# A change to a kernel

A Trainium2 kernel in raw Bass. Each change is traced through the code before it is run; then its result is given, and at the end why.

## The inputs

From the reference program:

~~~python
kernel_name = 'mk_decoder_postln_d1_seqx_r4_b80d73'
~~~

The reference program's inputs, by name, type and shape:

~~~text
x: float32 [2, 1024, 256]
ctx_1024: float32 [2, 64, 256]
mask_BxS2_ik0: int32 [2, 64]
L0_attn_qkv_w: float32 [768, 256]
L0_attn_qkv_b: float32 [768]
L0_attn_out_w: float32 [256, 256]
L0_attn_out_b: float32 [256]
L0_xattn_Wq: float32 [256, 256]
L0_xattn_Wk: float32 [256, 256]
L0_xattn_Wv: float32 [256, 256]
L0_xattn_Wo: float32 [256, 256]
L0_ffn_router_w: float32 [256, 16]
L0_ffn_router_b: float32 [16]
L0_ffn_w1: float32 [16, 256, 512]
L0_ffn_b1: float32 [16, 512]
L0_ffn_w2: float32 [16, 512, 256]
L0_ffn_b2: float32 [16, 256]
~~~

## The kernel

This version passes the check below. Parts that the changes do not touch are left out, as marked.

~~~python
from contextlib import ExitStack
import concourse.bass as bass
from concourse import mybir
from concourse.alu_op_type import AluOpType as ALU
F32 = mybir.dt.float32
F32R = mybir.dt.float32r
I32 = mybir.dt.int32
U32 = mybir.dt.uint32
ACT = mybir.ActivationFunctionType
AX = mybir.AxisListType
ds = bass.ds
P = 128
B, S, D = 2, 1024, 256
KD = D // P
NT = B * S // P
TPB = S // P
HEADS, DK, SK = 16, 16, 64
HPC = P // DK
HALF = P // 2
HPT = HPC // 2
PAIRS = HEADS // 2
# ... lines 22 to 24 left out
E, K, I = 16, 4, 512
KI = I // P
CAP = B * S
SLOT = 256
# ... lines 29 to 31 left out
HOME = D + E
TOKENS = B * S
LEAST = (TOKENS * K) // SLOT
PAIRS_LEAST = LEAST // 2
PAIRS_MOST = (LEAST + E) // 2
# ... lines 37 to 43 stand in the diff
PAD = 8 - K
KEEP_OK, BV_OK, AL_OK, WVO_OK, VO_OK, TURNED_OK, KT_OK, SETUP_DVE = 2, 4, 5, 6, 8, 15, 17, 18
RAMP = 4
UNROLLED = 8
BIAS = 2
# ... lines 49 to 52 left out
def done(t):
    return t + 1 + BIAS
def tile_of(k):
    return 1 - k if isinstance(k, int) and k < 2 else k
def is_causal(t):
    return isinstance(t, int) and B <= t < 2 * B
def freed(t):
    return t + 1
# ... lines 61 to 68 left out
def pipeline(eng, n, stages, ramp=None, ramp_steps=0, ending=None, unrolled=0, written=0, drain=True):
    depth = max(skew for skew, _ in stages)
    first = max(depth + depth % 2 + 2, unrolled)
    pairs = (n - first - written) // 2
    def static(t):
        for skew, fn in ramp if t < ramp_steps else ending if ending and t > n else stages:
            if 0 <= t - skew < n:
                fn(t - skew, (t - skew) % 2, (t - skew) // 2)
    for t in range(first):
        static(t)
    if pairs > 0:
        with eng.Fori(first // 2, first // 2 + pairs) as i:
            for q in range(2):
                for skew, fn in stages:
                    par = (q - skew) % 2
                    half = (q - skew - par) // 2
                    fn(i * 2 + (q - skew), par, i + half)
    for t in range(first + 2 * max(pairs, 0), n + depth if drain else n + 1):
        static(t)
# ... lines 88 to 105 left out
def decoder_layer(nc, x, ctx, mask, qkv_w, qkv_b, out_w, out_b, wq, wk, wv, wo,
# ... lines 107 to 113 left out
    with ExitStack() as stack:
# ... lines 115 to 117 left out
        def count(name):
            s = sem(name)
            names.append(s)
            return s
        def sb(name, shape, dt=F32, where=stack):
            return where.enter_context(nc.sbuf_tensor(name, shape, dt))
        ps = stack.enter_context(nc.psum_tensor("ps", [P, 8, 512], F32))
# ... lines 125 to 136 left out
        mv = sb("mv", [P, 2, 2])
        ve = sb("ve", [P, 2])
# ... lines 139 to 157 left out
        def sbe(name, shape, dt=F32):
            return sb(name, shape, dt, early)
# ... lines 160 to 162 left out
        blk = sbe("blk", [P, HPC])
        mask_i = sbe("mask_i", [P, B, SK], I32)
        keep = sbe("keep", [P, B, SK])
        hide = sbe("hide", [P, B, SK])
        hide_r = sbe("hide_r", [P, B, KD * HPT, SK], F32R)
# ... lines 168 to 181 left out
        kb = sbe("kb", [P, B * KD, HPT, SK])
        vb = sbe("vb", [P, B, PAIRS, PAIR])
        heads_on = sbe("heads_on", [P, PAIR])
        prob = sbe("prob", [P, 2, S])
        nmax = sbe("nmax", [P, 2])
# ... lines 187 to 193 stand in the diff
        lmax = sbe("lmax", [P, 2])
        lexp = sbe("lexp", [P, 2, E])
        top = sbe("top", [P, 2, K])
        mx8 = sbe("mx8", [P, 2, 8 - K + 8])
        at8 = sbe("at8", [P, 2, 8])
# ... lines 199 to 205 left out
        n_qkv = sbs("n_qkv", [P, 3 * KD, D])
# ... lines 207 to 213 left out
        cT2 = sbs("cT2", [P, KD, B, 2, SK])
# ... lines 215 to 286 left out
        ld_out = sem("ld_out"); ld_qk = sem("ld_qk"); ld_v = sem("ld_v"); ld_wx = sem("ld_wx"); ld_c = sem("ld_c"); ld_zero = sem("ld_zero"); ld_b2 = sem("ld_b2"); ld_r = sem("ld_r")
        c_pool = sem("c_pool"); c_dve = sem("c_dve"); c_pe = sem("c_pe"); c_act = sem("c_act")
        passed = sem("passed")
        low_ok = sem("low_ok"); c_mm = sem("c_mm"); ident_0 = sem("ident_0"); ident_ok = sem("ident_ok"); mask_ok = sem("mask_ok"); kv_ok = sem("kv_ok"); z_ok = sem("z_ok")
        xT_ps = sem("xT_ps"); v_ps = sem("v_ps")
        vh = sem("vh"); vl = sem("vl"); xres = sem("xres"); xTh = sem("xTh"); xTl = sem("xTl")
        q_ps = count("q_ps"); qh = count("qh"); ql = count("ql"); s_ps = count("s_ps")
        mx = count("mx"); mxs = count("mxs"); ex = count("ex"); tp = count("tp"); pth = count("pth"); ptl = count("ptl")
        o_ps = count("o_ps"); ri = count("ri"); res = count("res"); bns = count("bns"); bna = count("bna")
# ... lines 296 to 302 stand in the diff
        x1a = count("x1a"); x1u = count("x1u"); lgb = count("lgb"); lmx = count("lmx")
        lex = count("lex"); l8 = count("l8"); lrest = count("lrest")
        lmk = count("lmk"); lws = count("lws"); lwi = count("lwi")
        pos_ps = count("pos_ps"); lcar = count("lcar"); lpm = count("lpm"); lat = count("lat")
        lidx = count("lidx")
# ... lines 308 to 310 left out
        f_w2 = [sem("f_w20"), sem("f_w21")]; lsh = count("lsh")
        w1h = count("w1h"); w1l = count("w1l"); w2h = count("w2h"); w2l = count("w2l")
        gt = count("gt"); gth = count("gth"); gtl = count("gtl"); hps = count("hps"); gel = count("gel")
        hh = count("hh"); hl = count("hl"); yps = count("yps"); yok = count("yok")
        st_y = [[sem(f"st_y{p}{c}") for c in range(2)] for p in range(2)]
        gel_part = sem("gel_part"); hh_part = sem("hh_part"); hl_part = sem("hl_part"); yok_part = sem("yok_part")
        hm = count("hm"); hmon = count("hmon"); hmrow = count("hmrow")
# ... lines 318 to 332 left out
        def store_tiles(q, half, src, a, size):
            q.dma_start(half[a * P:(a + size) * P, :].rearrange("(a p) d -> p a d", p=P), src[:, a:a + size, 0:D]).then_inc(ld_sum, 16)
        b1e = shT[0:EARLY_STEPS].rearrange("p a c -> p (a c)")
        block = stack.enter_context(nc.Block())
# ... lines 337 to 346 stand in the diff
            for n, w in enumerate((wq, wk, wv, wo)):
                sp.dma_start(n_x[:, n], w.rearrange("(k p) c -> p k c", p=P)).then_inc(ld_wx, 16)
            sp.dma_start(n_ctx[:], ctx.rearrange("b s d -> (b s) d")).then_inc(ld_wx, 16)
            sp.dma_start(rb[:], router_b.rearrange("(o e) -> o e", o=1).broadcast_to([P, E])).then_inc(ld_r, 16)
            for kc in range(KD):
                sp.dma_start(rw[:, kc], router_w[kc * P:(kc + 1) * P, :]).then_inc(ld_r, 16)
            for s in names:
                sp.sem_inc(s, BIAS)
            for s in (w1h, w1l, w2h, w2l, gtl, hh, hl, hmon):
                sp.sem_inc(s, EARLY_STEPS)
# ... lines 357 to 359 left out
            with sp.Fori(0, E * CAP // (4 * SLOT)) as i:
                sp.dma_start(xg_dram[ds(i * (4 * SLOT), 4 * SLOT), :].rearrange("(g p c) d -> p g c d", g=4, p=P),
                             zeros[:].unsqueeze(1).broadcast_to([P, 4, SLOT // P, RW])).then_inc(ld_zero, 16)
# ... lines 363 to 444 left out
        @block.gpsimd
        def _(pool):
            pool.memset(ident[:], 0.0).then_inc(ident_0, 1)
            pool.wait_ge(ident_0, 1)
# ... lines 449 to 455 stand in the diff
            pool.iota(thr_i[:], [[SLOT, CAP // SLOT]], base=1, channel_multiplier=0).then_inc(c_pool, 1)
            pool.iota(even_i[:], [[2, PAIRS_MOST]], base=0, channel_multiplier=0).then_inc(c_pool, 1)
            pool.iota(sid_i[:], [[1, 1]], base=-EARLY_STEPS, channel_multiplier=1).then_inc(c_pool, 1)
            pool.iota(sid1_i[:], [[1, EARLY_STEPS]], base=0, channel_multiplier=0).then_inc(c_pool, 1)
            pool.iota(column_i[:], [[1, P]], base=0, channel_multiplier=0).then_inc(c_pool, 1)
            pool.iota(tile0_i[:], [[P, NT]], base=0, channel_multiplier=0).then_inc(c_pool, 1)
            pool.memset(x_all[:, :, D:RW], 0.0).then_inc(c_pool, 1)
            pool.iota(home_i[:], [[P, NT]], base=0, channel_multiplier=1).then_inc(c_pool, 1)
# ... lines 464 to 466 left out
            pool.wait_ge(c_pool, 14)
            pool.affine_select(tri[:], tri[:], [[1, P]], ALU.is_gt, 0.0, base=0, channel_multiplier=-1).then_inc(c_pool, 1)
            pool.affine_select(blk[:], blk[:], [[-DK, HPC]], ALU.is_ge, 0.0, base=0, channel_multiplier=1).then_inc(c_pool, 1)
            pool.affine_select(trie[:], trie[:], [[1, E], [-1, E]], ALU.is_ge, 0.0, base=0, channel_multiplier=0).then_inc(c_pool, 1)
            pool.wait_ge(c_pool, 17)
            pool.affine_select(blk[:], blk[:], [[DK, HPC]], ALU.is_ge, 0.0, base=DK - 1, channel_multiplier=-1).then_inc(c_pool, 1)
            pool.tensor_copy(iota16[:], iota16i[:]).then_inc(c_pool, 1)
            pool.tensor_copy(thr[:], thr_i[:]).then_inc(c_pool, 1)
            pool.tensor_copy(even[:], even_i[:]).then_inc(c_pool, 1)
            pool.tensor_copy(sid[:], sid_i[:]).then_inc(c_pool, 1)
            pool.tensor_copy(sid1[:], sid1_i[:]).then_inc(c_pool, 1)
            pool.tensor_copy(column[:], column_i[:]).then_inc(c_pool, 1)
            pool.tensor_copy(tile0[:], tile0_i[:]).then_inc(c_pool, 1)
            pool.tensor_copy(x_all[:, :, HOME], home_i[:]).then_inc(c_pool, 1)
            pool.wait_ge(c_pool, 26)
            pool.tensor_scalar(taken[:, 1, 1], iota16[:], float(CAP), 1.0, ALU.mult, ALU.add).then_inc(c_pool, 1)
            pool.memset(zeros[:], 0.0).then_inc(c_pool, 1)
            pool.iota(spare_i[:], [[1, SLOT // P]], base=TOKENS, channel_multiplier=SLOT // P).then_inc(c_pool, 1)
            pool.memset(b2s[:], 0.0).then_inc(c_pool, 1)
            pool.wait_ge(c_pool, 30)
# ... lines 487 to 492 left out
            pool.tensor_scalar(hide[:], keep[:], -1.0, -HIDDEN / HALF, ALU.add, ALU.mult).then_inc(mask_ok, 1)
# ... lines 494 to 496 left out
            for b in range(B):
                pool.tensor_copy(hide_r[:, b], hide[:, b].unsqueeze(1).broadcast_to([P, KD * HPT, SK])).then_inc(mask_ok, 1)
            pool.wait_ge(c_dve, VO_OK)
            for t in range(NT // 2):
                pool.wait_ge(xT_ps, t + 1)
                pool.tensor_tensor(x_all[:, 2 * t:2 * t + 2, 0:D], x_all[:, 2 * t:2 * t + 2, 0:D], vo[:].unsqueeze(1).broadcast_to([P, 2, D]), ALU.add).then_inc(xres, 1)
            pool.wait_ge(c_dve, SETUP_DVE)
            kv = 0
            def kv_step(ins, kv):
                ins.then_inc(kv_ok, 1)
                pool.wait_ge(kv_ok, kv + 1)
                return kv + 1
            for b in range(B):
                for hc in range(KD):
                    for r in range(2):
                        rows = slice(r * HALF, (r + 1) * HALF)
                        kv = kv_step(pool.tensor_tensor(kb[rows, b * KD + hc], kt[rows, hc, b * SK:(b + 1) * SK].unsqueeze(1).broadcast_to([HALF, HPT, SK]),
                                                        blk[rows, r * HPT:(r + 1) * HPT].unsqueeze(2).broadcast_to([HALF, HPT, SK]), ALU.mult), kv)
                for a in range(2):
                    rows = slice(a * SK, (a + 1) * SK)
                    kv = kv_step(pool.tensor_copy(vb[rows, b, :, a * DK:(a + 1) * DK],
                                                  v_sb[rows, b].rearrange("p (g h d) -> p g h d", h=2, d=DK)[:, :, a]), kv)
# ... lines 519 to 524 stand in the diff
            def causal(t, p, k):
                if is_causal(t):
                    pool.wait_ge(first_ok, t - B + 1)
# ... lines 528 to 533 stand in the diff
                pool.indirect_dma_start(
                    out=xg_dram, out_offset=bass.IndirectOffsetOnAxis(ap=idx[:, t, r:r + 1], axis=0),
                    in_=x_all[:, p * TPB + tile_of(k)], in_offset=None).then_inc(sc_early if t < EARLY_TILES else sc_late, 16)
            def ready(t):
                pool.wait_ge(lidx, done(t))
                pool.wait_ge(lsh, done(t))
                pool.wait_ge(x2, done(t))
                pool.sem_inc(passed, 1)
# ... lines 542 to 566 left out
            def results(t, p, k):
# ... lines 568 to 574 left out
                pool.sem_inc(passed, 1)
                early = isinstance(t, int) and t < EARLY_STEPS
                for c in range(2):
                    pool.indirect_dma_start(
                        out=sums[p], out_offset=bass.IndirectOffsetOnAxis(ap=home_row1[:, t, c:c + 1] if early else home_row[:, p, c:c + 1], axis=0),
                        in_=yb1[:, t, c] if early else yb[:, p, c], in_offset=None, compute_op=ALU.add).then_inc(st_y[p][c], 16)
            def no_results(t, p, k):
                pass
            def results_halved(t, p, k):
# ... lines 584 to 586 left out
                for c in range(2):
# ... lines 588 to 591 left out
                    pool.sem_inc(passed, 1)
                    pool.indirect_dma_start(
                        out=sums[p], out_offset=bass.IndirectOffsetOnAxis(ap=home_row[:, p, c:c + 1], axis=0),
                        in_=yb[:, p, c], in_offset=None, compute_op=ALU.add).then_inc(st_y[p][c], 16)
# ... lines 596 to 598 left out
            for m in range(NT // 2):
# ... lines 600 to 602 left out
                pool.tensor_tensor(trstd[:, m % 2], tve[:, m % 2], mhalf[:].broadcast_to([P, 2]), ALU.pow).then_inc(erst, 1)
        @block.tensor
        def _(pe):
# ... lines 606 to 619 left out
            def values(t):
# ... lines 621 to 624 left out
                for a in range(2):
                    rows = slice((2 * t + a) * P, (2 * t + a + 1) * P)
# ... lines 627 to 635 left out
            def turn_context():
# ... lines 637 to 639 left out
                pe.wait_ge(c_pool, 1)
# ... lines 641 to 666 left out
            pe.wait_ge(ld_qk, 16)
            for kc in range(KD):
                for ko in range(KD):
                    mm = pe.matmul(ps[:, 6, kc * D:(kc + 1) * D], n_qkv[:, ko, kc * P:(kc + 1) * P],
                                   n_qkv[:, KD + ko], start=ko == 0, stop=ko == KD - 1)
# ... lines 672 to 675 left out
            for kc in range(KD):
                for ko in range(KD):
                    mm = pe.matmul(ps[:, 7, kc * D:(kc + 1) * D], n_qkv[:, 2 * KD + ko, kc * P:(kc + 1) * P],
# ... lines 679 to 684 left out
            for kc in range(KD):
                for ko in range(KD):
                    mm = pe.matmul(ps[:, 4, D + kc:D + kc + 1], n_qkv[:, KD + ko, kc * P:(kc + 1) * P],
# ... lines 688 to 736 left out
            pe.wait_ge(c_pool, POOL_SETUP)
            def turn_p(t, p, k):
                pe.wait_ge(ex, done(t))
                pe.wait_ge(ptl, freed(t) + 1)
                for kt in range(TPB):
                    mm = pe.transpose(ps[:, 4 + kt // 4, (kt % 4) * P:(kt % 4 + 1) * P],
                                      prob[:, p, kt * P:(kt + 1) * P], ident[:])
                mm.then_inc(tp, 1)
            def attend(t, p, k):
                pe.wait_ge(ptl, done(t))
                pe.wait_ge(pth, done(t))
                pe.wait_ge(x1c, freed(t))
# ... lines 749 to 756 left out
                pe.wait_ge(res, done(upto(t, 1)))
                for kc in range(KD):
                    mm = pe.transpose(ps[:, 7, D + kc * P:D + (kc + 1) * P], xs[:, p, kc * P:(kc + 1) * P], ident[:])
                mm.then_inc(t1, 1)
            def cquery(t, p, k):
                if not (isinstance(t, int) and t < 2):
                    cquery_of(t, p, k)
                if isinstance(t, int) and t == 2:
                    turn_x1(NT - 1, (NT - 1) % 2, (NT - 1) // 2)
            def cquery_of(t, p, k):
                pe.wait_ge(cqc, freed(t) + 1)
                bank = query_bank(t)
                for oc in range(KD):
                    for ic in range(KD):
                        mm = pe.matmul(ps[:, bank, oc * P:(oc + 1) * P], wqT[:, ic, oc * P:(oc + 1) * P],
                                       x1T[:, ic, ds(p * S + tile_of(k) * P, P)], start=ic == 0, stop=ic == KD - 1)
                mm.then_inc(cq_ps, 1)
            def cscores(t, p, k):
                if not (isinstance(t, int) and t < 2):
                    cscores_of(t, p, k)
            def cscores_of(t, p, k):
                pe.wait_ge(cqc, done(t))
# ... lines 779 to 785 stand in the diff
                for hc in range(KD):
                    for r in range(2):
                        rows = slice(r * HALF, (r + 1) * HALF)
                        mm = pe.matmul(ps[:, r, hc * D:(hc + 1) * D], cq[rows, p, hc], kb[rows, p * KD + hc].rearrange("p h k -> p (h k)"),
                                       start=False, stop=hc == KD - 1)
                mm.then_inc(cs_ps, 1)
            def cturn_p(t, p, k):
                pe.wait_ge(cex, done(t))
                pe.wait_ge(cpc, freed(t) + 1)
                for pair in range(PAIRS):
                    g = SCORED.index(pair)
                    mm = pe.transpose(ps[:, 2 + pair // PPC, (pair % PPC) * P:(pair % PPC + 1) * P],
                                      prob[:, p, g * P:(g + 1) * P], ident[:])
                    if pair == PPC - 1:
                        mm.then_inc(ctpa, 1)
                mm.then_inc(ctp, 1)
# ... lines 802 to 808 left out
            def cattend_first(t, p, k):
                pe.wait_ge(cpca, done(t))
                pe.wait_ge(co, freed(t) + 1)
                attended(0, p)
            def cattend_rest(t, p, k):
                pe.wait_ge(cpc, done(t))
                attended(1, p).then_inc(co_ps, 1)
# ... lines 816 to 820 left out
            def bias_sums(half):
                pe.wait_ge(sh_act, 2)
                for a in range(2):
                    for i in range(4):
                        rows = slice(2 * E * i, 2 * E * (i + 1))
# ... lines 826 to 828 left out
            def project(t, p, k):
                pe.wait_ge(co, done(t))
                if isinstance(t, int) and t == 0:
                    pe.wait_ge(x1c, done(NT - 1))
# ... lines 833 to 840 left out
            def positions(t, p, k):
# ... lines 842 to 855 left out
                    turn_x1(t, p, k)
                if isinstance(t, int) and t == NT - 3:
                    cquery_of(1, 1, 0)
                    cscores_of(0, 0, 0)
# ... lines 860 to 867 stand in the diff
                    pe.wait_ge(b1c, 1)
                else:
                    pe.wait_ge(gth, done(t - 1))
                for c in range(2):
                    for kc in range(KD):
                        mm = pe.transpose(ps[:, 4, kc * SLOT + c * P:kc * SLOT + (c + 1) * P],
                                          xg[:, p, c, kc * P:(kc + 1) * P], ident[:])
                mm.then_inc(gt, 1)
            def up_early(t, p, k, half):
                if half == 0:
# ... lines 878 to 884 stand in the diff
                        pe.wait_ge(gel, done(t - 2))
                for j in range(half * KI // 2, (half + 1) * KI // 2):
                    for kc in range(KD):
                        mm = pe.matmul(ps[:, 2 * p + half, (j % 2) * SLOT:(j % 2 + 1) * SLOT], w1f[:, p, kc, j * P:(j + 1) * P], gT1[:, p, kc],
# ... lines 889 to 922 left out
            at(cturn_p, NT - 1)
            at(turn_early, 0)
            at(up_early, 0, 0)
            at(positions, NT - 3)
            at(project, NT - 2)
            at(cattend_first, NT - 1)
            at(turn_early, 1)
            at(cattend_rest, NT - 1)
            at(up_early, 0, 1)
            at(up_early, 1, 0)
            at(positions, NT - 2)
            at(project, NT - 1)
# ... lines 935 to 937 left out
            at(positions, NT - 1)
# ... lines 939 to 1025 left out
        def _(act):
# ... lines 1027 to 1029 left out
            act.dma_start(bo[:], out_b.rearrange("(o d) -> o d", o=1).broadcast_to([P, D])).then_inc(ld_c, 16)
            act.dma_start(mask_i[:].rearrange("p b k -> p (b k)"),
                          mask.rearrange("b k -> (b k)").rearrange("(o n) -> o n", o=1).broadcast_to([P, B * SK])).then_inc(ld_c, 16)
# ... lines 1033 to 1047 left out
            def q_high_of(t, p, k):
                act.wait_ge(q_ps, done(k))
                act.wait_ge(s_ps, freed(t) + 1)
                for jc in range(KD):
                    ins = act.activation(q_h[:, jc].rearrange("p a c -> p (a c)"), ps[:, 6, jc * 2 * P:(jc + 1) * 2 * P], ACT.Identity,
                                         bias=u[:, jc:jc + 1])
                ins.then_inc(qh, 1)
# ... lines 1055 to 1072 left out
            def exps(t, p, k):
# ... lines 1074 to 1077 left out
                act.activation(prob[:, p], ps[:, score_bank(t, p):score_bank(t, p) + 2].rearrange("p b c -> p (b c)"), ACT.Exp,
                               bias=nmaxs[:, p:p + 1], scale=1.0 / 16.0, accum_out=rsum[:, p:p + 1]).then_inc(ex, 1)
            def x1_turned(t, p, k):
                act.wait_ge(t1, done(t))
                act.activation(x1T[:, :, ds(t * P, P)], ps[:, 7, D:2 * D].rearrange("p (k c) -> p k c", c=P),
                               ACT.Copy).then_inc(x1c, 1)
# ... lines 1084 to 1092 left out
            def p_out(t, p, k):
                act.wait_ge(ctpa, done(t))
                act.wait_ge(co_ps, freed(t) + 1)
                act.activation(cpT[:, 0:PAIRS // 2].rearrange("p k c -> p (k c)"), ps[:, 2], ACT.Copy).then_inc(cpca, 1)
                act.wait_ge(ctp, done(t))
                act.activation(cpT[:, PAIRS // 2:PAIRS].rearrange("p k c -> p (k c)"), ps[:, 3], ACT.Copy).then_inc(cpc, 1)
            def cexps(t, p, k):
# ... lines 1100 to 1107 stand in the diff
            def neg_max(t, p, k):
                act.wait_ge(l8, done(t))
                act.activation(lmax[:, p:p + 1], mx8[:, p, PAD:PAD + 1], ACT.Copy, scale=-1.0).then_inc(lmx, 1)
            def pack_shares(half):
                act.wait_ge(lsh, done(half * (NT // 2) + NT // 2 - 1))
                for a in range(2):
                    ins = act.activation(shares[:, half, a].rearrange("p (b j e) -> p b j e", b=B, e=2 * E),
                                         x_all[:].rearrange("p (b h j a) c -> p b h j a c", b=B, h=2, a=2)[:, :, half, :, a, D:RW], ACT.Copy)
                ins.then_inc(sh_in, 1)
# ... lines 1117 to 1119 left out
            def rexps(t, p, k):
                act.wait_ge(lmx, done(t))
                act.wait_ge(lsh, freed(t))
                act.activation(lexp[:, p], lg[:, p, 0:E], ACT.Exp, bias=lmax[:, p:p + 1]).then_inc(lex, 1)
            def top_sum(t, p, k):
                act.wait_ge(lwi, freed(t))
                act.activation(top[:, p], mx8[:, p, PAD:PAD + K], ACT.Exp, bias=lmax[:, p:p + 1], accum_out=wsum[:, p:p + 1]).then_inc(lws, 1)
# ... lines 1127 to 1137 left out
            pipeline(act, NT, [(2, p_high), (4, last_x1_turned), (0, q_high), (1, last_exps)])
            pipeline(act, NT, [(4, neg_max), (4, rexps), (4, top_sum), (2, p_out), (1, cexps), (2, x1_again), (0, q_out)],
                     ramp=[(4, neg_max), (4, rexps), (4, top_sum), (2, p_out), (0, q_out), (1, cexps), (2, x1_again)], ramp_steps=RAMP,
                     unrolled=UNROLLED, drain=False)
# ... lines 1142 to 1145 left out
            def gelus_early(t, p, k):
                act.wait_ge(hps, done(t))
                act.wait_ge(yps, freed(t))
                for j in range(KI):
                    ins = act.activation(hf[:, p, j], ps[:, 2 * p + j // 2, (j % 2) * SLOT:(j % 2 + 1) * SLOT],
                                         ACT.Gelu, bias=b1s1[:, j, t:t + 1])
                ins.then_inc(gel, 1)
            def y_early(t, p, k):
# ... lines 1154 to 1156 left out
                for c in range(2):
                    ins = act.activation(yb1[:, t, c], ps[:, 5, c * D:(c + 1) * D], ACT.Copy, scale=home1[:, t, c, ds(expert, 1)])
                ins.then_inc(yok, 1)
# ... lines 1160 to 1190 left out
            def y_out(t, p, k):
# ... lines 1192 to 1197 left out
                act.sem_inc(passed, 1)
                for c in range(2):
                    ins = act.activation(yb[:, p, c], ps[:, 6 + p, c * D:(c + 1) * D], ACT.Copy, scale=home_on[:, p, c, ds(expert, 1)])
                ins.then_inc(yok, 1)
            def y_out_halved(t, p, k):
# ... lines 1203 to 1207 left out
                act.sem_inc(passed, 1)
                for c in range(2):
                    act.activation(yb[:, p, c], ps[:, 6 + p, c * D:(c + 1) * D], ACT.Copy,
                                   scale=home_on[:, p, c, ds(expert, 1)]).then_inc(yok_part if c == 0 else yok, 1)
# ... lines 1212 to 1221 left out
            def gelus(t, p, k):
# ... lines 1223 to 1227 left out
                for j in range(KI):
                    ins = act.activation(hf[:, p, j], ps[:, 2 + 2 * p + j // 2, (j % 2) * SLOT:(j % 2 + 1) * SLOT],
                                         ACT.Gelu, bias=b1s[:, j, ds(t, 1)])
                ins.then_inc(gel, 1)
# ... lines 1232 to 1235 left out
            def gelus_halved(t, p, k):
# ... lines 1237 to 1240 left out
                for half in range(2):
                    js = slice(half * KI // 2, (half + 1) * KI // 2)
                    for j in range(js.start, js.stop):
                        ins = act.activation(hf[:, p, j], ps[:, 2 + 2 * p + j // 2, (j % 2) * SLOT:(j % 2 + 1) * SLOT],
                                             ACT.Gelu, bias=b1s[:, j, ds(t, 1)])
                    ins.then_inc(gel_part, 1)
# ... lines 1247 to 1250 left out
            def y_split(t, p, k):
# ... lines 1252 to 1254 left out
                for c in range(2):
                    act.activation(y_h[:, c], ps[:, 6 + p, c * D:(c + 1) * D], ACT.Copy, scale=home_on[:, p, c, ds(expert, 1)]).then_inc(yhh, 1)
# ... lines 1257 to 1261 left out
            for m in range(NT // 2):
                act.wait_ge(shift_ok, m + 1)
                for a in range(2):
                    act.activation(ot[:, 2 * m + a], ps[:, m, a * D:(a + 1) * D], ACT.Identity,
                                   bias=shift[:, m % 2, a:a + 1], scale=trstd[:, m % 2, a:a + 1]).then_inc(eo, 1)
        @block.vector
        def _(dve):
            n = [0]
            def step(ins):
                n[0] += 1
                ins.then_inc(c_dve, 1)
            def low(o, src, hi):
                step(dve.tensor_tensor(o, src, f(hi), ALU.subtract))
            flat = "p k c -> p (k c)"
            def x_low(t):
                dve.wait_ge(xTh, t + 1)
                dve.tensor_tensor(xT_l[:, :, t * 2 * P:(t + 1) * 2 * P], ps[:, t % 2].rearrange("p (k c) -> p k c", k=KD),
                                  f(xT_h[:, :, t * 2 * P:(t + 1) * 2 * P]), ALU.subtract).then_inc(xTl, 1)
            def v_low(t):
                dve.wait_ge(vh, t + 1)
                dve.tensor_tensor(v_l[:, 2 * t:2 * t + 2].rearrange("p a d -> p (a d)"), ps[:, 2 + t % 2],
                                  f(v_h[:, 2 * t:2 * t + 2].rearrange("p a d -> p (a d)")), ALU.subtract).then_inc(vl, 1)
# ... lines 1284 to 1288 left out
            for kc in range(KD):
                step(dve.tensor_copy(bvr[:, kc], bv[:, kc:kc + 1].broadcast_to([P, P])))
# ... lines 1291 to 1301 left out
            step(dve.tensor_tensor(vo[:], ps[:, 4, 0:D], bo[:], ALU.add))
# ... lines 1303 to 1306 left out
            def row_max_of(t, p, k):
                dve.wait_ge(s_ps, done(t))
                dve.wait_ge(ex, freed(t))
                dve.tensor_reduce(nmax[:, p:p + 1], ps[:, score_bank(t, p):score_bank(t, p) + 2].rearrange("p b c -> p (b c)"), AX.X, ALU.max).then_inc(mx, 1)
# ... lines 1311 to 1315 left out
            def q_low_of(t, p, k):
                dve.wait_ge(qh, done(k))
                dve.wait_ge(s_ps, freed(t) + 1)
                for jc in range(KD):
                    ins = dve.scalar_tensor_tensor(q_l[:, jc].rearrange("p a c -> p (a c)"), ps[:, 6, jc * 2 * P:(jc + 1) * 2 * P], u[:, jc:jc + 1],
                                                   f(q_h[:, jc].rearrange("p a c -> p (a c)")), ALU.add, ALU.subtract)
                ins.then_inc(ql, 1)
            for t in range(NT // 2):
# ... lines 1324 to 1332 left out
                if t == 3:
                    dve.wait_ge(c_pe, 6)
                    step(dve.tensor_copy(cT[:].rearrange(flat), ps[:, 4, 0:D]))
                    for a in range(2):
                        step(dve.tensor_copy(cT2[:, :, :, a], ps[:, 4, 0:D].rearrange("p (k b s) -> p k b s", b=B, s=SK)))
                    dve.wait_ge(ident_ok, 1 + KD)
                    for kc in range(KD):
                        step(dve.scalar_tensor_tensor(router_of(kc), ps[:, 4, D:D + E], -1.0 / D, rw[:, kc], ALU.mult, ALU.add))
                    assert n[0] == TURNED_OK, n[0]
                if t == 4:
                    dve.wait_ge(c_mm, 4)
                    step(dve.tensor_tensor(kt[:].rearrange("p k (b s) -> p k b s", s=SK), ps[:, 5, 0:D].rearrange("p (k b s) -> p k b s", b=B, s=SK),
                                           keep[:].unsqueeze(1).broadcast_to([P, KD, B, SK]), ALU.mult))
# ... lines 1346 to 1353 left out
            def p_low(t, p, k):
                dve.wait_ge(pth, done(t))
                dve.wait_ge(o_ps, freed(t) + 1)
                dve.tensor_tensor(pT_l[:].rearrange(flat), ps[:, 4:6].rearrange("p b c -> p (b c)"), f(pT_h[:].rearrange(flat)),
                                  ALU.subtract).then_inc(ptl, 1)
            def finish(t, p, k):
# ... lines 1360 to 1362 left out
                dve.wait_ge(o_ps, done(t))
                dve.scalar_tensor_tensor(yres[:, p], ps[:, 7, 0:D], rinv[:, p:p + 1],
                                         x_all[:, ds(t, 1), 0:D].rearrange("p a d -> p (a d)"), ALU.mult, ALU.add).then_inc(res, 1)
                dve.wait_ge(res, done(t))
                dve.bn_stats(bn[:, p], yres[:, p]).then_inc(bns, 1)
# ... lines 1368 to 1375 stand in the diff
                dve.tensor_scalar(xs[:, p], yres[:, p], mv[:, p, 0:1], rstd[:, p:p + 1], ALU.subtract, ALU.mult).then_inc(x1, 1)
            heads = "p (h k) -> p h k"
            def scored(t, p):
                if is_causal(t):
                    return prob[:, p].rearrange(heads, k=SK)
                return ps[:, 0:2].rearrange("p b (h k) -> p (b h) k", k=SK)
            def first_scores(t, p, k):
                if is_causal(t):
                    dve.wait_ge(cs_ps, done(t))
                    dve.wait_ge(ctp, freed(t))
                    dve.tensor_copy(prob[:, p], ps[:, 0:2].rearrange("p b c -> p (b c)")).then_inc(first_ok, 1)
            def head_max(t, p, k):
                if not (isinstance(t, int) and t == 0):
                    head_max_of(t, p, k)
            def head_max_of(t, p, k):
                if is_causal(t):
# ... lines 1392 to 1412 stand in the diff
                    norm1(t, p, k)
            pipeline(dve, NT, [(3, last_finish), (2, p_low), (3, early_norm1), (1, row_max), (0, q_low)])
            def head_inv(t, p, k):
                dve.wait_ge(co_ps, done(t))
# ... lines 1417 to 1421 left out
            def stats2(t, p, k):
                dve.wait_ge(cy, done(t))
                dve.bn_stats(bn[:, p], summed).then_inc(cbns, 1)
            def aggr2(t, p, k):
# ... lines 1426 to 1434 stand in the diff
                                  ALU.subtract, ALU.mult).then_inc(x2, 1)
            def logits_out(t, p, k):
                dve.wait_ge(crst, done(t))
                dve.wait_ge(lex, freed(t))
                dve.scalar_tensor_tensor(lg[:, p, 0:E], ps[:, 7, P:P + E], rstd[:, p:p + 1], rb[:], ALU.mult, ALU.add).then_inc(lgb, 1)
            def largest(t, p, k):
                dve.wait_ge(lgb, done(t))
                dve.wait_ge(lws, freed(t))
                dve.sem_inc(passed, 1)
                dve.max(mx8[:, p, PAD:PAD + 8], lg[:, p, 0:E]).then_inc(l8, 1)
            def without_top(t, p, k):
                dve.wait_ge(l8, done(t))
                dve.sem_inc(passed, 1)
# ... lines 1448 to 1452 left out
            def share_sum(t, p, k):
                dve.wait_ge(lws, done(t))
                dve.reciprocal(winv[:, p:p + 1], wsum[:, p:p + 1]).then_inc(lwi, 1)
            def all_shares(t, p, k):
# ... lines 1457 to 1460 left out
            def rows_of(t, p, k):
                dve.wait_ge(pos_ps, done(t))
                dve.wait_ge(lcar, freed(t) + 1)
                dve.tensor_tensor(taken[:, p], ps[:, 6, D:D + 2 * E].rearrange("p (a e) -> p a e", e=E),
                                  taken[:, 1 - p, 1].unsqueeze(1).broadcast_to([P, 2, E]), ALU.add).then_inc(lcar, 1)
            def chosen_rows(t, p, k):
                dve.wait_ge(lcar, done(t))
                dve.tensor_tensor(posm[:, p], taken[:, p, 0], f(mk[:, p]), ALU.mult).then_inc(lpm, 1)
            def slots(t, p, k):
                dve.wait_ge(lpm, done(t))
                dve.sem_inc(passed, 1)
                dve.max(at8[:, p], posm[:, p]).then_inc(lat, 1)
            def indices(t, p, k):
                dve.wait_ge(lat, done(t))
                dve.tensor_scalar(idx[:, ds(t, 1), :].rearrange("p a r -> p (a r)"), at8[:, p, 0:K], -1.0, None, ALU.add).then_inc(lidx, 1)
# ... lines 1476 to 1486 stand in the diff
                m[0] += 1
                ins.then_inc(tb_dve, 1)
                dve.wait_ge(tb_dve, m[0])
            def table_early(t, p, k):
                if isinstance(t, int) and t == EARLY_TILES - 1:
                    tstep(dve.scalar_tensor_tensor(cnt[:], iota16[:], -float(CAP), taken[:, p, 1], ALU.mult, ALU.add))
                    tstep(dve.scalar_tensor_tensor(cmp8[:], cnt[:].unsqueeze(2).broadcast_to([P, E, NB]), -float(SLOT - 1),
                                                   thr[:].unsqueeze(1).broadcast_to([P, E, NB]), ALU.add, ALU.is_gt))
                    tstep(dve.tensor_reduce(full[:], cmp8[:], AX.X, ALU.add))
                    tstep(dve.tensor_tensor(cmpe[:], trie[:], full[:].unsqueeze(1).broadcast_to([P, E, E]), ALU.mult))
                    tstep(dve.tensor_reduce(ends1[:], cmpe[:], AX.X, ALU.add))
                if isinstance(t, int) and t == EARLY_TILES:
                    tstep(dve.tensor_tensor(past1[:], ends1[0:1].unsqueeze(1).broadcast_to([1, EARLY_STEPS, E]),
                                            sid1[:].unsqueeze(2).broadcast_to([1, EARLY_STEPS, E]), ALU.is_le))
                    tstep(dve.tensor_reduce(es1[:], past1[:], AX.X, ALU.add))
                    tstep(dve.tensor_tensor(past1[:], past1[:], full[0:1].unsqueeze(1).broadcast_to([1, EARLY_STEPS, E]), ALU.mult))
                    tstep(dve.tensor_reduce(st1[:], past1[:], AX.X, ALU.add))
                    tstep(dve.tensor_tensor(st1[:], sid1[:], st1[:], ALU.subtract))
                    tstep(dve.tensor_scalar(st1[:], st1[:], float(SLOT), None, ALU.mult))
                    tstep(dve.tensor_copy(tab1[:, EARLY_STEPS:2 * EARLY_STEPS], es1[:]))
                    dve.scalar_tensor_tensor(tab1[:, 0:EARLY_STEPS], es1[:], float(CAP), st1[:], ALU.mult, ALU.add).then_inc(tb1, 1)
                if isinstance(t, int) and t == EARLY_TILES + 1:
                    tstep(dve.tensor_tensor(kept[:], full[:], ends1[:], ALU.subtract))
                    tstep(dve.tensor_scalar(kept[:], kept[:], float(EARLY_STEPS), 0.0, ALU.add, ALU.max))
# ... lines 1511 to 1514 left out
                dve.tensor_copy(home1[:, t], xg[:, p, :, D:HOME + 1]).then_inc(hm, 1)
            def early_homes(t, p, k):
                if t == NT - 3:
                    at(early_home, 0)
# ... lines 1519 to 1525 stand in the diff
            tstep(dve.tensor_tensor(cmp8[:], cnt[:].unsqueeze(2).broadcast_to([P, E, NB]),
                                    thr[:].unsqueeze(1).broadcast_to([P, E, NB]), ALU.is_gt))
            tstep(dve.tensor_reduce(ntile[:], cmp8[:], AX.X, ALU.add))
            tstep(dve.tensor_tensor(ntile[:], ntile[:], kept[:], ALU.subtract))
            tstep(dve.tensor_tensor(cmpe[:], trie[:], ntile[:].unsqueeze(1).broadcast_to([P, E, E]), ALU.mult))
            tstep(dve.tensor_reduce(ends[:], cmpe[:], AX.X, ALU.add))
            tstep(dve.tensor_scalar(past[:], ends[0:NSTEP], sid[:], None, ALU.is_le))
            tstep(dve.tensor_reduce(es[:], past[:], AX.X, ALU.add))
            tstep(dve.tensor_tensor(past2[:], past[:], ntile[0:NSTEP], ALU.mult))
            tstep(dve.tensor_reduce(st[:], past2[:], AX.X, ALU.add))
            tstep(dve.tensor_scalar(stepe[:], iota16[0:NSTEP], es[:], None, ALU.is_equal))
            tstep(dve.tensor_tensor(shift1[:], stepe[:], kept[0:NSTEP], ALU.mult))
            tstep(dve.tensor_reduce(row[:], shift1[:], AX.X, ALU.add))
            tstep(dve.tensor_tensor(row[:], row[:], st[:], ALU.subtract))
            tstep(dve.tensor_scalar(row[:], row[:], sid[:], float(SLOT), ALU.add, ALU.mult))
            tstep(dve.scalar_tensor_tensor(row[:], es[:], float(CAP), row[:], ALU.mult, ALU.add))
# ... lines 1542 to 1544 left out
            tstep(dve.tensor_reduce(npf[:], begun[:], AX.X, ALU.add))
            tstep(dve.tensor_scalar(more_pairs[:], npf[0:1], float(EARLY_STEPS // 2 - PAIRS_LEAST), None, ALU.add))
# ... lines 1547 to 1555 left out
            def split_up(t, p, k):
# ... lines 1557 to 1560 left out
                dve.tensor_tensor(w1_l[:, p], w1f[:, p], f(w1_h[:, p]), ALU.subtract).then_inc(w1l, 1)
            def w2_low(t, p, k):
                dve.wait_ge(w2h, done(t))
                dve.wait_ge(yps, freed(t))
                dve.tensor_tensor(w2_l[:, p], w2f[:, p], f(w2_h[:, p]), ALU.subtract).then_inc(w2l, 1)
# ... lines 1566 to 1574 left out
            def g_low(t, p, k):
                dve.wait_ge(gth, done(t))
                dve.wait_ge(hps, freed(t))
                dve.tensor_tensor(gT_l[:, p].rearrange(flat), ps[:, p], f(gT_h[:, p].rearrange(flat)), ALU.subtract).then_inc(gtl, 1)
            def h_low(t, p, k):
                dve.wait_ge(hh, done(t))
                dve.wait_ge(yps, freed(t))
                dve.tensor_tensor(h_l[:, p], hf[:, p], f(h_h[:, p]), ALU.subtract).then_inc(hl, 1)
            def h_low_halved(t, p, k):
                dve.wait_ge(yps, freed(t))
                for half in range(2):
                    js = slice(half * KI // 2, (half + 1) * KI // 2)
                    dve.wait_ge(hh_part, half + 1)
                    dve.tensor_tensor(h_l[:, p, js], hf[:, p, js], f(h_h[:, p, js]), ALU.subtract).then_inc(hl_part, 1)
# ... lines 1589 to 1594 left out
            def choose(t, p, k):
                dve.wait_ge(hmon, done(t))
                for c in range(2):
                    dve.tensor_scalar(away[:, c], tile0[:], -1.0, home_on[:, p, c, E:E + 1], ALU.mult, ALU.add).then_inc(tb_dve, 1)
                dve.wait_ge(tb_dve, TABLE_STEPS + 2)
                for c in range(2):
                    dve.tensor_tensor(chosen[:, c], column[:].unsqueeze(1).broadcast_to([P, NT, P]),
                                      away[:, c].unsqueeze(2).broadcast_to([P, NT, P]), ALU.is_equal).then_inc(tb_dve, 1)
                expert = dve.value_load(tab[1:2, ds(t, 1)], min_val=0, max_val=E - 1)
                dve.wait_ge(yhh, 2)
                for c in range(2):
                    dve.scalar_tensor_tensor(y_l[:, c], ps[:, 6 + p, c * D:(c + 1) * D], home_on[:, p, c, ds(expert, 1)], f(y_h[:, c]),
                                             ALU.mult, ALU.subtract).then_inc(yll, 1)
# ... lines 1608 to 1616 left out
            for m in range(NT // 2):
                dve.wait_ge(eb, 1 + m // 2 % 2)
                dve.wait_ge(odd_in[m // 2], 16)
                dve.tensor_tensor(ps[:, m], ps[:, m], total2[:, 2 * m:2 * m + 2].rearrange("p a d -> p (a d)"), ALU.add).then_inc(odd_ok, 1)
            for m in range(NT // 2):
# ... lines 1622 to 1634 left out
                dve.tensor_scalar(tve[:, m % 2], tmv[:, m % 2, :, 1], EPS, None, ALU.add).then_inc(evar, 1)
# ... lines 1636 to 1653 left out
~~~

## The check

Each version is built for the chip and then run in the instruction-level simulator with its race detector on. The run must end, and the outputs must be finite and agree with the reference within bounds. A version can fail by a data race, a semaphore race, a deadlock, NaN or inf, wrong values, a read of memory that it has not written, or a refusal by the build. The simulator fills memory that was never written with NaN and refuses most reads of bytes that still belong to an earlier tile.

## Change 1, to the kernel above

~~~diff
--- before.py
+++ after.py
@@ -37,7 +37,8 @@
 NSTEP = 2 * PAIRS_MOST
 EPS = 1e-5
 NEG = -10000.0
-HIDDEN = NEG * 4.0
+SCORE = 0.25
+HIDDEN = NEG
 POOL_SETUP = 30
 TABLE_STEPS = 36
 LOWEST, TAKEN = -3.0e38, -2.0e38
@@ -187,7 +188,7 @@
         nmaxs = sbe("nmaxs", [P, 2])
         rsum = sbe("rsum", [P, 2])
         rinv = sbe("rinv", [P, 2])
-        hmax = sbe("hmax", [P, 2, HEADS])
+        hneg = sbe("hneg", [P, 2, HEADS])
         hinv = sbe("hinv", [P, KD, P])
         lg = sbe("lg", [P, 2, E + 8 - K])
         rest = sbe("rest", [P, 2, E + 8 - K])
@@ -296,7 +297,7 @@
         var = count("var"); rst = count("rst"); x1 = count("x1")
         t1 = count("t1"); x1c = count("x1c")
         cq_ps = count("cq_ps"); cqc = count("cqc"); cs_ps = count("cs_ps"); first_ok = sem("first_ok"); causal_ok = sem("causal_ok")
-        cmx = count("cmx"); csub = count("csub"); cex = count("cex"); ctp = count("ctp"); ctpa = count("ctpa"); cpca = count("cpca"); cpc = count("cpc"); co_ps = count("co_ps")
+        cmx = count("cmx"); cex = count("cex"); ctp = count("ctp"); ctpa = count("ctpa"); cpca = count("cpca"); cpc = count("cpc"); co_ps = count("co_ps")
         cinv = count("cinv"); co = count("co");
         cy = count("cy"); cbns = count("cbns"); cbna = count("cbna")
         cvar = count("cvar"); crst = count("crst"); x2 = count("x2")
@@ -337,10 +338,10 @@
         @block.sync
         def _(sp):
             sp.dma_start(n_out[:], out_w.rearrange("(k p) c -> p k c", p=P)).then_inc(ld_out, 16)
-            sp.dma_start(n_qkv[:, 0:2 * KD], qkv_w[0:2 * D].rearrange("(k p) c -> p k c", p=P)).then_inc(ld_qk, 16)
             def load_x(t):
                 sp.dma_start(x_all[:, 2 * t:2 * t + 2, 0:D], x_rows[t * 2 * P:(t + 1) * 2 * P, :].rearrange("(a p) d -> p a d", p=P)).then_inc(pair_in[t], 16)
             load_x(0)
+            sp.dma_start(n_qkv[:, 0:2 * KD], qkv_w[0:2 * D].rearrange("(k p) c -> p k c", p=P)).then_inc(ld_qk, 16)
             sp.dma_start(n_qkv[:, 2 * KD:3 * KD], qkv_w[2 * D:3 * D].rearrange("(k p) c -> p k c", p=P)).then_inc(ld_v, 16)
             for t in range(1, NT // 2):
                 load_x(t)
@@ -449,7 +450,7 @@
             pool.affine_select(ident[:], ident[:], [[-1, P]], ALU.not_equal, 1.0, base=0, channel_multiplier=1).then_inc(ident_ok, 1)
             pool.memset(ones[:], 1.0).then_inc(c_pool, 1)
             pool.memset(tri[:], 1.0).then_inc(c_pool, 1)
-            pool.memset(blk[:], 1.0).then_inc(c_pool, 1)
+            pool.memset(blk[:], SCORE).then_inc(c_pool, 1)
             pool.memset(mhalf[:], -0.5).then_inc(c_pool, 1)
             pool.memset(trie[:], 1.0).then_inc(c_pool, 1)
             pool.iota(iota16i[:], [[1, E]], base=0, channel_multiplier=0).then_inc(c_pool, 1)
@@ -519,6 +520,9 @@
                     if b == 0:
                         kv = kv_step(pool.memset(heads_on[rows, a * DK:(a + 1) * DK], 1.0), kv)
             def root(t, p, k):
+                pool.wait_ge(bna, done(t))
+                pool.sem_inc(passed, 1)
+                pool.tensor_scalar(ve[:, p:p + 1], mv[:, p, 1:2], EPS, None, ALU.add).then_inc(var, 1)
                 pool.wait_ge(var, done(t))
                 pool.tensor_tensor(rstd[:, p:p + 1], ve[:, p:p + 1], mhalf[:], ALU.pow).then_inc(rst, 1)
             pipeline(pool, NT, [(0, root)])
@@ -528,6 +532,8 @@
                     pool.affine_select(prob[:, p].rearrange("p (h k) -> p h k", k=SK), prob[:, p].rearrange("p (h k) -> p h k", k=SK),
                                        [[0, HEADS], [-1, SK]], ALU.is_ge, HIDDEN, base=0, channel_multiplier=1).then_inc(causal_ok, 1)
             def root2(t, p, k):
+                pool.wait_ge(cbna, done(t))
+                pool.tensor_scalar(ve[:, p:p + 1], mv[:, p, 1:2], EPS, None, ALU.add).then_inc(cvar, 1)
                 pool.wait_ge(cvar, done(t))
                 pool.tensor_tensor(rstd[:, p:p + 1], ve[:, p:p + 1], mhalf[:], ALU.pow).then_inc(crst, 1)
             def send(t, p, k, r):
@@ -779,7 +785,7 @@
                 if isinstance(t, int) and is_causal(t - 1):
                     pe.wait_ge(first_ok, t - B)
                 else:
-                    pe.wait_ge(csub, freed(t) + 1)
+                    pe.wait_ge(cex, freed(t) + 1)
                 for r in range(2):
                     rows = slice(r * HALF, (r + 1) * HALF)
                     pe.matmul(ps[:, r], ones_r[rows], hide_r[rows, p].rearrange("p h k -> p (h k)"), start=True, stop=False)
@@ -860,8 +866,8 @@
             pipeline(pe, NT, [(2, turn_p), (4, last_turn_x1), (1, last_scores), (0, query), (2, attend)],
                      ramp=[(1, scores), (2, turn_p), (4, last_turn_x1), (0, query), (2, attend)], ramp_steps=3)
             pe.wait_ge(ld_b2, 16 * 4)
-            pipeline(pe, NT, [(1, cscores), (2, cturn_p), (4, positions), (3, project), (2, cattend_first),
-                              (0, cquery), (2, cattend_rest)], unrolled=UNROLLED, drain=False)
+            pipeline(pe, NT, [(1, cscores), (2, cturn_p), (0, cquery), (4, positions), (2, cattend_first),
+                              (3, project), (2, cattend_rest)], unrolled=UNROLLED, drain=False)
             def turn_early(t, p, k):
                 pe.wait_ge(f_x[p], 16 * k + 16)
                 if t == 0:
@@ -878,7 +884,7 @@
                     pe.wait_ge(gth, done(t))
                     pe.wait_ge(f_w1[p], 16 * k + 16)
                     if t == 0:
-                        pe.wait_ge(csub, done(NT - 1))
+                        pe.wait_ge(cex, done(NT - 1))
                     elif t == 1:
                         pe.wait_ge(cpc, done(NT - 1))
                     else:
@@ -1100,8 +1106,14 @@
                 if not (isinstance(t, int) and t == 0):
                     cexps_of(t, p, k)
             def cexps_of(t, p, k):
-                act.wait_ge(csub, done(t))
-                act.activation(prob[:, p], prob[:, p], ACT.Exp, scale=0.25).then_inc(cex, 1)
+                act.wait_ge(cmx, done(t))
+                if not is_causal(t):
+                    act.wait_ge(ctp, freed(t))
+                for h in range(HEADS):
+                    own = slice(h * SK, (h + 1) * SK)
+                    ins = act.activation(prob[:, p, own], prob[:, p, own] if is_causal(t) else ps[:, h * SK // 512, h * SK % 512:h * SK % 512 + SK], ACT.Exp,
+                                         bias=hneg[:, p, h:h + 1])
+                ins.then_inc(cex, 1)
             def x1_again(t, p, k):
                 act.wait_ge(x1u, freed(t))
                 act.activation(x1q[:, p], x1T[:, :, ds(p * S + tile_of(k) * P, P)], ACT.Copy).then_inc(x1a, 1)
@@ -1368,8 +1380,6 @@
                 dve.wait_ge(bns, done(t))
                 dve.sem_inc(passed, 1)
                 dve.bn_aggr(mv[:, p], bn[:, p]).then_inc(bna, 1)
-                dve.wait_ge(bna, done(t))
-                dve.tensor_scalar(ve[:, p:p + 1], mv[:, p, 1:2], EPS, None, ALU.add).then_inc(var, 1)
             def norm1(t, p, k):
                 dve.wait_ge(rst, done(t))
                 dve.wait_ge(t1, freed(t))
@@ -1392,21 +1402,13 @@
                     dve.wait_ge(causal_ok, t - B + 1)
                 else:
                     dve.wait_ge(cs_ps, done(t))
-                dve.tensor_reduce(hmax[:, p], scored(t, p), AX.X, ALU.max).then_inc(cmx, 1)
-            def sub_max(t, p, k):
+                dve.tensor_reduce(hneg[:, p], scored(t, p), AX.X, ALU.max, negate=True).then_inc(cmx, 1)
+            def late_norm1(t, p, k):
                 if isinstance(t, int) and t == 1:
                     norm1(NT - 1, (NT - 1) % 2, (NT - 1) // 2)
-                if not (isinstance(t, int) and t == 0):
-                    sub_max_of(t, p, k)
-            def sub_max_of(t, p, k):
-                dve.wait_ge(cmx, done(t))
-                dve.wait_ge(ctp, freed(t))
-                dve.tensor_tensor(prob[:, p].rearrange(heads, k=SK), scored(t, p),
-                                  hmax[:, p].unsqueeze(2).broadcast_to([P, HEADS, SK]), ALU.subtract).then_inc(csub, 1)
             def last_finish(t, p, k):
                 if isinstance(t, int) and t == NT - 1:
                     head_max_of(0, 0, 0)
-                    sub_max_of(0, 0, 0)
                 finish(t, p, k)
             def early_norm1(t, p, k):
                 if not (isinstance(t, int) and t == NT - 1):
@@ -1426,9 +1428,6 @@
                 dve.wait_ge(cbns, done(t))
                 dve.sem_inc(passed, 1)
                 dve.bn_aggr(mv[:, p], bn[:, p]).then_inc(cbna, 1)
-            def var2(t, p, k):
-                dve.wait_ge(cbna, done(t))
-                dve.tensor_scalar(ve[:, p:p + 1], mv[:, p, 1:2], EPS, None, ALU.add).then_inc(cvar, 1)
             def norm2(t, p, k):
                 dve.wait_ge(crst, done(t))
                 dve.tensor_scalar(halves(x_all[:, ds(p * TPB + tile_of(k), 1), 0:D].rearrange("p a d -> p (a d)")), summed, mv[:, p, 0:1], rstd[:, p:p + 1],
@@ -1476,11 +1475,11 @@
             dve.wait_ge(ld_r, 16 * 3)
             dve.wait_ge(low_ok, 2)
             order = [(3, head_inv), (4, logits_out), (3, head_norm), (4, largest), (4, norm2), (4, without_top), (4, chosen_mask),
-                     (1, head_max), (1, sub_max), (4, rows_of), (3, stats2), (4, chosen_rows),
-                     (3, aggr2), (4, slots), (3, var2), (4, indices), (4, share_sum), (4, all_shares)]
+                     (1, head_max), (4, rows_of), (3, stats2), (4, chosen_rows),
+                     (3, aggr2), (4, slots), (4, indices), (4, share_sum), (4, all_shares)]
             ramp = [(3, head_inv), (4, logits_out), (3, head_norm), (1, first_scores), (4, largest), (4, norm2), (4, without_top), (4, chosen_mask),
-                    (1, head_max), (1, sub_max), (4, rows_of), (3, stats2), (4, chosen_rows),
-                    (3, aggr2), (4, slots), (3, var2), (4, indices), (4, share_sum), (4, all_shares)]
+                    (1, head_max), (1, late_norm1), (4, rows_of), (3, stats2), (4, chosen_rows),
+                    (3, aggr2), (4, slots), (4, indices), (4, share_sum), (4, all_shares)]
             m = [0]
             NB = CAP // SLOT
             def tstep(ins):
@@ -1519,7 +1518,7 @@
                     at(early_home, 1)
             ending = [(3, head_inv), (3, head_norm), (4, logits_out), (4, largest), (4, norm2), (4, without_top), (4, chosen_mask),
                       (4, rows_of), (4, chosen_rows), (4, share_sum), (4, slots), (4, all_shares), (4, indices),
-                      (3, stats2), (3, aggr2), (3, var2), (4, early_homes)]
+                      (3, stats2), (3, aggr2), (4, early_homes)]
             pipeline(dve, NT, order + [(4, table_early)], ramp=ramp, ramp_steps=2 * B + 1, ending=ending, unrolled=UNROLLED, written=ROUNDED_OUT)
             dve.wait_ge(lcar, done(NT - 1))
             tstep(dve.scalar_tensor_tensor(cnt[:], iota16[:], -float(CAP), taken[:, (NT - 1) % 2, 1], ALU.mult, ALU.add))
~~~

### Trace

1. The hunks, in order:
- Constants: `SCORE = 0.25` is new, and `HIDDEN` goes from -40000 to -10000.
- SBUF: `hmax` becomes `hneg`, with the same [P, 2, 16] shape.
- Semaphores: `csub` is dropped.
- Sync queue: the load of `x` pair 0 is issued before the qk weights.
- `blk` is filled with 0.25.
- `root` and `root2` on gpsimd take over the writes of `ve`, with `var` and `cvar`.
- `cscores_of` and `up_early` wait on `cex` in place of `csub` (banks 0 and 1).
- PE order: `cquery` moves ahead of `positions`, and `cattend_first` ahead of `project`.
- `cexps_of`: sixteen activations with bias `hneg`, reading PSUM banks 0/1 or `prob`.
- DVE: the variance adds and `sub_max` go, `head_max` negates, and `late_norm1` stands in the ramp only.

2. Scale. `blk` is multiplied into `kb`, so scores reach PSUM already multiplied by 0.25. The two later `affine_select` calls on `blk` only put 0.0 outside the band. `hide` is `(keep - 1) * 156.25`. The `ones_r` matmul sums 64 rows of it, giving -10000, and 156.25 is exact in few bits. Formerly -40000 was multiplied by 0.25 inside Exp, so the value is the same. Causal positions are filled with `HIDDEN` = -10000 after scaling, which is consistent. Exp now has no scale and adds the bias -max. The arithmetic agrees.

3. Does negation give the right sign? `tensor_reduce(hneg[:, p], scored(t, p), AX.X, ALU.max, negate=True)` must yield -max. `bias=hneg[:, p, h:h + 1]` is a [P, 1] operand, and the Trainium skill gives ACTIVATE as func(scale*in + bias). The `negate` keyword appears nowhere else in the printed lines; read as negating the result, it is what the bias needs.

4. PSUM indexing. h = 0 gives bank 0 columns 0 to 63; h = 7 gives bank 0, 448 to 511; h = 8 gives bank 1, 0 to 63; h = 15 gives bank 1, 448 to 511. This matches the `(h k)` view in `scored`. ScalarE may read PSUM. Only the last activation increments `cex`; the ScalarE queue is strict FIFO, so the earlier fifteen precede it.

5. Can PE overwrite banks 0/1 while ACT reads? `cscores_of(t)` waits `cex` at freed(t)+1 = t+2, which is done(t-1). For t = 1 that is 3, tile 0 finished. For t = 2 it is 4, tile 1. For t = 3 and 4 it waits `first_ok` at 1 and 2, because tiles 2 and 3 were copied to `prob` and their Exp reads `prob` instead. For t = 5 it waits `cex` 7 = done(4). At the end `up_early(0)` writes banks 0 and 1 after `cex` done(15) = 18. DVE's own reads precede, through `cmx`. Every read is covered.

6. Is `hneg` overwritten while ACT still reads it? Formerly the reader was DVE; now the reader is another engine, and `head_max_of` has no direct wait on `cex`. The write for tile t hits the slot of t-2.
- t = 2: `cs_ps(2)` comes after PE waited `cex` 4, so tile 0 is done.
- t = 3: PE passed that same wait earlier in its queue, which covers tile 1.
- t = 4: `cscores(4)` waits `first_ok` in place of `cex`, so `cex(2)` must come from another wait. PE step 4 runs `cscores(3)` and then `cturn_p(2)`, which waits `cex` done(2) = 5, before step 5 issues `cscores(4)`. `cs_ps(4)` therefore implies it.
- t = 5 and later wait `cex(t-1)` directly; t = 10 needs `cex(8)` and gets `cex(9)`.
- t = 15: the same, with `cex(14)`.

7. `prob` slots. Non-causal `cexps_of(t)` waits `ctp` freed(t) = t+1 = done(t-2), the transpose of the previous occupant. Causal tiles have this in `first_scores`, and then `causal_ok` and `cmx` order pool, DVE and ACT. Tiles 0 and 1 pass on the bias of 2. Is self-attention's `turn_p(14)` or `turn_p(15)` still reading? `head_max_of(0)` runs in `last_finish` at NT-1, step 18, after `p_low(15)` at step 17 waited `pth`, which follows `tp`. `cmx(0)` therefore implies those transposes are finished.

8. `ve` and `mv` on gpsimd. `root(t)` waits `bna`, writes `ve`, waits `var` done(t), then uses `ve`. The wait between the two Pool instructions exists, and their partitions are the same. Overwrite of `mv[:, p]` by `bn_aggr(t)`: DVE ran `norm1(t-2)` earlier, which waited `rst`, which follows both Pool reads. In the cross phase `aggr2(t)` runs at step t+3, and `norm2(t-2)` with its `crst` wait at step t+2. At the handover, `norm1(15)` runs in `late_norm1(1)` at step 2, before `aggr2(1)` at step 4, and `norm1(14)` before `aggr2(0)`. `rstd` is rewritten only after `cbna(t)`, by which point DVE has issued `logits_out(t-2)` and `norm2(t-2)` ahead of it in its FIFO. `var` and `cvar` keep one producer besides the bias increments, so the totals stay t+3.

9. Is `norm1(15)` still issued exactly once? `late_norm1` is in `ramp` at skew 1; t = 1 falls at step 2, below `ramp_steps` = 5. The steady order lacks it and needs none. `head_max_of(0)` stays in `last_finish`.

10. Cycles from the PE reorder. At step 2, PE runs `cscores(1)`, `cturn_p(0)`, and `cquery(2)` with `turn_x1(15)`. That last needs DVE's `late_norm1(1)`, which follows `head_max(1)`, needing `cs_ps(1)`, already issued. In a middle step T, `cquery(T)` waits `cqc(T-1)`, which ACT gives in step T-1. `cattend_first(T-2)` waits `cpca`, from `p_out(T-2)`, whose ACT predecessors wait on `l8(T-4)` and the like. DVE reaches those without `project(T-3)`, since `stats2(T-3)` stands after `largest` and `rows_of`. `project(T-3)` needs `co(T-3)`, which `cattend_first` also needed. At T = 16 the tail `at` calls continue at `positions(13)` and `project(14)`, so no tile is skipped. No cycle appears.

11. Banks for the moved `cquery`: `query_bank`, `attended` and the destination of `project` are in left-out lines, so a collision of the earlier write with a DVE reader cannot be settled. The printed wait `cqc` covers its ACT reader.

12. The load swap keeps separate semaphores (`ld_qk`, `pair_in[0]`, `ld_v`), each counted alone. Forecast: the riskiest new access is ACT's reading of `hneg`, ordered for tile 4 by `cturn_p(2)` waiting `cex` ahead of `cscores(4)`; that line closes it.

13. Forecast: the riskiest new access is ACT's reading of `hneg`, ordered for tile 4 only by `cturn_p(2)` waiting `cex` ahead of `cscores(4)`; that line closes it. What remains is the unseen query bank. A pass is expected.

Verdict before the run: it passes the check (chance of passing: 79 in 100).

### Result

The version failed with a data race.

~~~text
PsumBankConflict: PSUM bank conflict (core 0): PE WRITE(ps) and the earlier Activation READ(ps) both use PSUM bank 7, partitions 0-31, and nothing orders them: the earlier instruction is Activation instruction #108 and engine PE is only synchronized with Activation instructions through #107.
Prior Instruction I-3910 : ACT Activation wait:S[t1]>=17 out=[dt.float32@x1T_set+1792:[[4096, 128], [2048, 2], [1, 128]]] in=[dt.float32@ps_set+3840:[[4096, 128], [1, 256]], 0, 1, 0] func=ActivationFunctionType.Copy  update:S[x1c]++1
Current Instruction I-2489 :  PE Matmult wait:S[res]>=18 out=[dt.float32@ps_set+3840:[[4096, 128], [1, 128]]] in=[dt.float32@ident_set:[[128, 128], [1, 128]], dt.float32@xs_set+256:[[512, 128], [1, 128]]] start_tensor_calc=True stop_tensor_calc=True is_transpose=True tile_size=(128, 128) tile_position=(0, 0) 
~~~

## Trying a fix

The PE write transposes `xs` with p = 1 after `res` >= 18 = done(15): it is `turn_x1(15)`, issued by `cquery` at t == 2. The Activation read waits `t1` >= 17 = done(14) and writes `x1T` at 1792 = 14 * 128: it is `x1_turned(14)`, reading bank 7 from column D. In self-attention `attend(t + 1)` waits `x1c` done(t - 1) before `turn_x1(t)`; no tile 16 exists to do that for tile 15. Formerly `cattend_first(0)` preceded `cquery(2)`, and its `cpca` wait covered ACT's earlier read. Moving `cquery` ahead removed that cover, and `cturn_p(0)`'s `cex` wait evidently reaches only an earlier ACT instruction. A direct `x1c` wait on tile 14 keeps the new order. `project(0)`, the other printed place at this handover, already waits `x1c`.

~~~diff
--- before.py
+++ after.py
@@ -769,4 +769,5 @@
                     cquery_of(t, p, k)
                 if isinstance(t, int) and t == 2:
+                    pe.wait_ge(x1c, done(NT - 2))
                     turn_x1(NT - 1, (NT - 1) % 2, (NT - 1) // 2)
             def cquery_of(t, p, k):
~~~

`x1c` reaches done(14) = 17 only when the conflicting read has completed, so the transposes start after it. ACT needs `turn_x1(14)` for that copy, and PE has issued it already; it does not need `turn_x1(15)`, so no cycle is visible. No count changes. The remaining risk is that the earlier `cquery` exposes another reader through `query_bank` or the other left-out bank choices. A pass is likelier than not. Chance of passing: 77 in 100.

The patched version passed the check.

The run confirms that the `x1c` wait on tile 14 orders the reported pair and that no second fault shows in the simulator; the patched version was not run on a chip. It cures the fault with only the order needed: the move of `cquery` stays, and what is given up is overlap of `turn_x1(15)` and later PE work with that read. That `cturn_p(0)`'s `cex` wait "evidently reaches only an earlier ACT instruction" is inferred, since the issue of `cexps_of(0)` is left out. A wait inside `turn_x1` would also serve.

## Why change 1 failed

The rule that decides is the checker's: two engines may not use one bank in the same quadrant of 32 partitions unless something orders them. Before the change, `cpca` did, because `p_out(0)` stands behind the read in ACT's FIFO. By the Trainium skill a TensorE write overlapping a ScalarE read in one bank and quadrant raises `PSUM_COLLISION` and mostly returns wrong data; how often they would meet was not measured.

The trace in hindsight. Steps 10 and 11 failed. Step 10 named the issue of `turn_x1(15)` inside `cquery(2)` but tested it only for a cycle. Step 11 then treated the moved stage as if `query_bank` were its only write, saying "The printed wait `cqc` covers its ACT reader". Bank 7's ACT reader was never checked, although `turn_x1` prints its target `ps[:, 7, D + kc * P:D + (kc + 1) * P]` and `x1_turned` its source `ps[:, 7, D:2 * D]`.

Listing the waits that stood between the stage's old and new places would have shown `cattend_first`'s `cpca`. The patched version passed with the moved `cquery` in place, so the query bank that step 13 left open brought no failure.

Step 10 also said PE runs `cscores(1)` at step 2; the guard `t < 2` skips it there, and where that work is issued is not printed. Step 13 ranked `hneg` as the riskiest access, wrongly.

To carry over. When a stage moves ahead of another on one engine's queue, list the waits it no longer follows, and check them against everything that the stage reads or writes, PSUM by bank and quadrant, including work tucked into it for one trip.
